# A change to a kernel

A Trainium2 kernel in raw Bass. Each change is traced through the code before it is run; then its result is given, and at the end why.

## The inputs

From the reference program:

~~~python
kernel_name = 'mk_decoder_postln_d1_seqx_r8_2a3434'
~~~

The reference program's inputs, by name, type and shape:

~~~text
x: float32 [4, 256, 256]
ctx_2048: float32 [4, 512, 256]
mask_BxS2_bk0: bool [4, 512]
L0_attn_Wq: float32 [2048, 256]
L0_attn_Wk: float32 [2048, 256]
L0_attn_Wv: float32 [2048, 256]
L0_attn_Wg: float32 [2048, 256]
L0_attn_Wo: float32 [256, 2048]
L0_attn_Ws1: float32 [16, 256]
L0_attn_Ws2: float32 [1024, 16]
L0_attn_bs2: float32 [1024]
L0_attn_g_norm_weight: float32 [128]
L0_ffn_router_weight: float32 [256]
L0_ffn_router_bias: float32 [1]
L0_ffn_w1: float32 [256, 1024]
L0_ffn_b1: float32 [1024]
L0_ffn_w2: float32 [1024, 256]
L0_ffn_b2: float32 [256]
~~~

## The kernel

This version passes the check below. Parts that the changes do not touch are left out, as marked.

~~~python
import numpy as np
import concourse.bass as bass
from concourse import mybir
from contextlib import ExitStack
F32 = mybir.dt.float32
F32R = mybir.dt.float32r
U8 = mybir.dt.uint8
I32 = mybir.dt.int32
ALU = mybir.AluOpType
ACT = mybir.ActivationFunctionType
AX = mybir.AxisListType.X
B, T, D = 4, 256, 256
H, DK, M, R = 16, 128, 64, 16
S2 = 512
DFF = 1024
P = 128
KT = D // P
TT = T // P
PAIRS = H // 2
UNITS = PAIRS * B
MT = S2 // P
FT = DFF // P
CLAMP = 32.0
EPS = 1e-5
NEG = -1e30
C_COS, C_SIN, C_TRI, C_ID, C_ONES, C_ONECOL, C_HALF, C_END = 0, 256, 512, 640, 768, 896, 897, 905
V_GN, V_B1, V_RW, V_RB, V_B2, V_END = 0, 1, 9, 265, 266, 522
W_QK, W_S, W_END = 1024, KT * 1024, KT * 1024 + 128
def decoder_layer(nc, x_tok, x_feat, w_pairs, wo_pairs, ws1, consts, vectors, ctx_feat, ctx_tok,
                  mask, w1, w2, out):
    ctx = ExitStack()
    with ctx:
        def sb(name, shape, dt=F32):
            return ctx.enter_context(nc.sbuf_tensor(name, shape, dt))
        def sem(name):
            return ctx.enter_context(nc.semaphore(name))
# ... lines 37 to 45 left out
        xl = sb("xl", [P, KT, B * T], F32R)
        s1 = sb("s1", [P, B * T], F32R)
        wraw = sb("wraw", [P, W_END])
        wh = sb("wh", [P, KT, 1024], F32R)
# ... lines 50 to 110 left out
        hTh, hTl = (a[:, :, :].rearrange("p k (f t) -> p (k f) t", t=T) for a in (xh, xl))
        x2h, x2l = (s1[:, n * KT * T:(n + 1) * KT * T].rearrange("p (k t) -> p k t", t=T) for n in range(2))
        w2s = rot[:, 0:FT * D].rearrange("p (f d) -> p f d", d=D)
        w2h, w2l = sb("w2h", [P, FT, D], F32R), sb("w2l", [P, FT, D], F32R)
        ps = ctx.enter_context(nc.psum_tensor("ps", [P, 8, 512], F32))
# ... lines 116 to 125 left out
        wv_hi, ws_hi, wo_hi, w_wo = sem("wv_hi"), sem("ws_hi"), sem("wo_hi"), sem("w_wo")
        gn_ok, x0_hi, x_hi, x_ok = sem("gn_ok"), sem("x0_hi"), sem("x_hi"), sem("x_ok")
        ws1_hi, ws1_ok, s1_mm, s1_full, s1_ok = (sem(n) for n in ("ws1_hi", "ws1_ok", "s1_mm", "s1_full", "s1_ok"))
        s1_cp = sem("s1_cp")
        pe_q, pe_k, pe_s, pe_vg, pe_est, pe_c, pe_a, pe_p, pe_qet, pe_w2, pe_o, pe_ogt, pe_wo = (
            sem("pe_" + n) for n in ("q", "k", "s", "vg", "est", "c", "a", "p", "qet", "w2", "o", "ogt", "wo"))
        ac_swq, ac_swk, ac_at, ac_ogh, ac_es, ac_exp, ac_val, ac_qet, ac_th, ac_est, ac_wt, ac_sq = (
            sem("ac_" + n) for n in ("swq", "swk", "at", "ogh", "es", "exp", "val", "qet", "th", "est", "wt", "sq"))
        ve_ss, ve_zs, ve_ze, ve_at, ve_og, ve_qcos, ve_kcos, ve_ok, ve_mx, ve_sc, ve_ogl, ve_qsin = (
# ... lines 135 to 158 left out
        xraw = ctxf[:, 0:2, :, :].rearrange("p b k s -> p (b k s)").rearrange("p (k t) -> p k t", k=KT)
        s1_raw = ctxt[:, 0, :, :].rearrange("p m d -> p (m d)")
        S1_CHUNKS = ((6, slice(0, T)), (6, slice(T, 2 * T)), (7, slice(2 * T, 4 * T)))
        def after(eng, semaphore, count):
            if not isinstance(count, int) or count > 0:
                eng.wait_ge(semaphore, count)
        def over_main(eng, step):
            step(0, 0, 0)
            with eng.Fori(0, PAIRS - 1) as i:
                for b in range(1, B):
                    step(4 * i + b, i, b)
                step(4 * i + 4, i + 1, 0)
            for b in range(1, B):
                step(4 * (PAIRS - 1) + b, PAIRS - 1, b)
        SCORE_BANK, H_BANK = (1, 0), (3, 7, 2, 6)
        OUT_PARTS = [(b, slice(0, TT)) for b in range(B - 1)] + [(B - 1, slice(tt, tt + 1)) for tt in range(TT)]
        def is_last(u):
            return isinstance(u, int) and u == UNITS - 1
        def is_first(u):
            return isinstance(u, int) and u == 0
        def has_next_pair(p):
            return not (isinstance(p, int) and p == PAIRS - 1)
        with nc.Block() as block:
            @block.sync
            def _(sp):
# ... lines 184 to 195 left out
                sp.dma_start(acc[:, :, :], x_tok).then_inc(ld_xt, 16)
                sp.wait_ge(x_ok, 2)
                sp.wait_ge(s1_ok, 2)
                sp.dma_start(ctxf[:, :, :, :], ctx_feat).then_inc(ld_tail, 16)
# ... lines 200 to 215 left out
            def _(pe):
                def passes(o, pairs, first=True, last=True):
                    ops = [x for (ah, al, bh, bl) in pairs for x in ((ah, bh), (ah, bl), (al, bh))]
                    for n, (a, b) in enumerate(ops):
                        mm = pe.matmul(o, a, b, start=first and n == 0, stop=last and n == len(ops) - 1)
                    return mm
                def project_qk(n, p, b):
                    after(pe, ve_qcos, n)
                    after(pe, ac_swq, n)
                    if is_first(n):
                        pe.wait_ge(wq0_ok, 1)
                    elif b == 0:
                        pe.wait_ge(w_qk, p + 1)
                    cols = slice(b * T, (b + 1) * T)
                    for m in range(4):
                        if m == 2:
                            if is_first(n):
                                pe.wait_ge(w_qk, 1)
                            after(pe, ve_kcos, n)
                            after(pe, ac_swk, n)
                            after(pe, ve_enz, n)
                        o = (ps_q if m < 2 else ps_k)[:, (m % 2) * T:(m % 2 + 1) * T]
                        f = slice(m * P, (m + 1) * P)
                        mm = passes(o, [(wh[:, k, f], wl[:, k, f], xh[:, k, cols], xl[:, k, cols]) for k in range(KT)])
                        if m == 1:
                            mm.then_inc(pe_q, 1)
                    mm.then_inc(pe_k, 1)
                def project_vg(n, p, b):
                    after(pe, ac_val, TT * n)
                    after(pe, ac_th, TT * n)
                    after(pe, ve_gate, n)
                    after(pe, ve_og, n - 1)
                    after(pe, ac_sq, n - 1)
                    after(pe, ve_acc, n - 2)
                    if b == 0:
                        pe.wait_ge(w_vg, p + 1)
                    for tt in range(TT):
                        t = slice((b * TT + tt) * P, (b * TT + tt + 1) * P)
                        passes(ps_vg[:, tt, :], [(xh[:, k, t], xl[:, k, t], wh[:, k, W_QK - 512:W_QK], wl[:, k, W_QK - 512:W_QK]) for k in range(KT)]).then_inc(pe_vg, 1)
                def slots(n, p, b):
                    after(pe, ve_sc, n)
                    if b == 0:
                        pe.wait_ge(w_s, p + 1)
                    for tt in range(TT):
                        t = slice((b * TT + tt) * P, (b * TT + tt + 1) * P)
                        mm = pe.matmul(ps_s[:, tt * P:(tt + 1) * P], s1[:, t], ws2[:, :], start=True, stop=True)
                    mm.then_inc(pe_s, 1)
                def slot_sums(n):
                    pe.wait_ge(ac_es, n + 1)
                    after(pe, ac_ogh, n - 1)
                    after(pe, ve_ogl, n - 1)
                    for tt in range(TT):
                        mm = pe.transpose(ps_est[:, tt * P:(tt + 1) * P], es[:, tt, :], ident)
                    mm.then_inc(pe_est, 1)
                    pe.wait_ge(ve_kcos, n + 1)
                    pe.wait_ge(ac_swk, n + 1)
                    pe.wait_ge(ve_esl, n + 1)
                    c1 = ps_c[:, P:2 * P]
                    pe.matmul(ps_c, tri_r[:, 0:P], esh[:, :, :].rearrange("p a m -> p (a m)"), start=True, stop=False)
                    pe.matmul(c1, tri_r[:, P:2 * P], esh[:, 0, :], start=False, stop=False)
                    pe.matmul(c1, tri_r[:, P:2 * P], esl[:, 0, :], start=False, stop=False)
                    pe.matmul(ps_c, tri_r[:, 0:P], esl[:, :, :].rearrange("p a m -> p (a m)"), start=False, stop=True).then_inc(pe_c, 1)
                def scores(u):
                    pe.wait_ge(po_qr, u + 1)
                    pe.wait_ge(po_kr, u + 1)
                    after(pe, ve_wt, 2 * u)
                    for h in range(2):
                        a = h * T
                        pe.matmul(ps_aw[:, h, 0:T], kr[:, a:a + P], qr[:, a:a + T], start=True, stop=True)
                        pe.matmul(ps_aw[:, h, T:T + P], kr[:, a + P:a + T], qr[:, a + P:a + T], start=True, stop=True).then_inc(pe_a, 1)
                def slot_scores(u):
                    pe.wait_ge(ve_at, 2 * u + 2)
                    after(pe, ac_qet, u)
                    for h in range(2):
                        m = slice(h * M, (h + 1) * M)
                        pe.matmul(ps_p[:, h * M:(h + 1) * M], at[:, h, 0:P], es[:, 0, m], start=True, stop=True)
                        pe.matmul(ps_p[:, (2 + h) * M:(3 + h) * M], at[:, h, P:T], es[:, 0, m], start=True, stop=False)
                        mm = pe.matmul(ps_p[:, (2 + h) * M:(3 + h) * M], at[:, h, T:T + P], es[:, 1, m], start=False, stop=True)
                    mm.then_inc(pe_p, 1)
                def turn_probs(u):
                    pe.wait_ge(po_qe, u + 1)
                    for tt in range(TT):
                        mm = pe.transpose(ps_qet[:, tt * P:(tt + 1) * P], qe[:, tt, :], ident)
                    mm.then_inc(pe_qet, 1)
                def token_weights(u, b):
                    pe.wait_ge(ac_qet, u + 1)
                    pe.wait_ge(ac_est, u + 1)
                    if not is_last(u):
                        pe.wait_ge(ve_sc, u + 2)
                    for h in range(2):
                        m = slice(h * M, (h + 1) * M)
                        e = esT[m, b % 2, :]
                        pe.matmul(ps_aw[:, h, 0:T], e[:, 0:P], qeT[m, 0:T], start=True, stop=True)
                        pe.matmul(ps_aw[:, h, T:T + P], e[:, P:T], qeT[m, P:T], start=True, stop=True).then_inc(pe_w2, 1)
                def outputs(u, b):
                    pe.wait_ge(ve_wt, 2 * u + 2)
                    if not is_last(u):
                        pe.wait_ge(ac_val, TT * (u + 2))
                        pe.wait_ge(ac_th, TT * (u + 2))
                        pe.wait_ge(ve_gate, u + 2)
                    for h in range(2):
                        d = slice(h * DK, (h + 1) * DK)
                        v = val[:, b % 2, :, d]
                        pe.matmul(ps_o[:, h * P:(h + 1) * P], wt[:, h, 0:P], v[:, 0, :], start=True, stop=True)
                        pe.matmul(ps_o[:, (2 + h) * P:(3 + h) * P], wt[:, h, P:T], v[:, 0, :], start=True, stop=False)
                        mm = pe.matmul(ps_o[:, (2 + h) * P:(3 + h) * P], wt[:, h, T:T + P], v[:, 1, :], start=False, stop=True)
                    mm.then_inc(pe_o, 1)
                def turn_outputs(u):
                    pe.wait_ge(ve_og, u + 1)
                    if is_last(u):
                        pe.wait_ge(ac_est, u + 1)
                    else:
                        pe.wait_ge(ac_est, u + 2)
                    for g in range(4):
                        mm = pe.transpose(ps_ogt[:, g * P:(g + 1) * P], og[:, g, :], ident)
                    mm.then_inc(pe_ogt, 1)
                def project_out(u, p, b):
                    pe.wait_ge(ac_ogh, u + 1)
                    pe.wait_ge(ve_ogl, u + 1)
                    if b == 0:
                        pe.wait_ge(w_wo, p + 1)
                    if not is_last(u):
                        if isinstance(u, int) and u == UNITS - 2:
                            pe.wait_ge(ac_val, TT * (u + 2))
                            pe.wait_ge(ac_th, TT * (u + 2))
                            pe.wait_ge(ve_gate, u + 2)
                        else:
                            pe.wait_ge(ac_val, TT * (u + 3))
                            pe.wait_ge(ac_th, TT * (u + 3))
                            pe.wait_ge(ve_gate, u + 3)
                    else:
                        pe.wait_ge(ve_acc, u)
                    bank = 4 if is_last(u) else 3
                    for tt in range(TT):
                        mm = passes(ps[:, bank, tt * D:(tt + 1) * D], [(ogh[:, 2 * tt + h, :], ogl[:, 2 * tt + h, :], woh[:, h, :], wol[:, h, :]) for h in range(2)])
                    mm.then_inc(pe_wo, 1)
                def slot_inner(c):
                    bank, t = S1_CHUNKS[c]
                    passes(ps[:, bank, 0:t.stop - t.start], [(ws1h[:, k, :], ws1l[:, k, :], xh[:, k, t], xl[:, k, t]) for k in range(KT)]).then_inc(s1_mm, 1)
                pe.wait_ge(x_ok, 1)
                project_qk(0, 0, 0)
                pe.wait_ge(ws1_ok, 1)
                slot_inner(0)
                pe.wait_ge(ld_con, 16)
                pe.wait_ge(mval_ok, 1)
                pe.matmul(ps[:, 7, 0:B], ones[0:1, :], mval[:, :], start=True, stop=True).then_inc(pe_valid, 1)
                project_vg(0, 0, 0)
                pe.wait_ge(s1_ok, 1)
                slots(0, 0, 0)
                pe.wait_ge(valid_ok, 1)
                slot_sums(0)
                pe.wait_ge(x_ok, 2)
                pe.wait_ge(s1_full, 1)
                slot_inner(1)
                pe.wait_ge(ac_est, 1)
                slot_inner(2)
                def turn_x1(b):
                    pe.wait_ge(t_x1, b + 1)
                    if b == 0:
                        pe.wait_ge(ve_qcos, UNITS)
                    else:
                        pe.wait_ge(t_prob, TT * b)
                    for tt in range(TT):
                        for k in range(KT):
                            mm = pe.transpose(ps[:, 0, (tt * KT + k) * P:(tt * KT + k + 1) * P], acc[:, b * TT + tt, k * P:(k + 1) * P], ident)
                    mm.then_inc(t_x1T, 1)
                def memory_scores(b, tt):
                    pe.wait_ge(t_x1Ts, b + 1)
                    if b == 0 and tt == 0:
                        pe.wait_ge(ve_enz, UNITS)
                        pe.wait_ge(mask_ok, 1)
                    if b > 0:
                        pe.wait_ge(t_prob, TT * b)
                    o = ps[:, SCORE_BANK[tt], :]
                    pe.matmul(o, one_r[:, :], mneg[:, b, :], start=True, stop=False)
                    for k in range(KT):
                        mm = pe.matmul(o, x1T[:, tt, k, :], ctxf[:, b, k, :], start=False, stop=(k == KT - 1))
                    mm.then_inc(t_sc, 1)
                def turn_memory(b):
                    if b == 0:
                        pe.wait_ge(ve_acc, UNITS - 1)
                        pe.wait_ge(ve_wt, 2 * UNITS)
                    for tt in range(TT):
                        pe.wait_ge(t_prob, TT * b + tt + 1)
                        if b > 0 and tt == 0:
                            pe.wait_ge(t_gelu, FT * (b - 1) + 2)
                        if b == 1 and tt == 1:
                            pe.wait_ge(ve_acc, UNITS)
                        if b > 1 and tt == 1:
                            pe.wait_ge(t_x3, b - 1)
                        for m in range(MT):
                            mm = pe.transpose(ps[:, 3 + tt, m * P:(m + 1) * P], prob[:, tt, m * P:(m + 1) * P], ident)
                        mm.then_inc(t_pT, 1)
                def readout(b):
                    for tt in range(TT):
                        pe.wait_ge(t_pTs[tt], b + 1)
                        if tt == 0:
                            after(pe, t_x2p, b)
                        for m in range(MT):
                            mm = pe.matmul(ps[:, 5, tt * D:(tt + 1) * D], probT[:, tt, m, :], ctxt[:, b, m, :], start=(m == 0), stop=(m == MT - 1))
                    mm.then_inc(t_r, 1)
                def turn_x2(b):
                    pe.wait_ge(t_x2, b + 1)
                    for k in range(KT):
                        for tt in range(TT):
                            mm = pe.transpose(ps[:, 6, (k * TT + tt) * P:(k * TT + tt + 1) * P], acc[:, b * TT + tt, k * P:(k + 1) * P], ident)
                    mm.then_inc(t_x2T, 1)
                def hidden(b):
                    pe.wait_ge(t_x2l, b + 1)
                    if b == 0:
                        pe.wait_ge(w1_ok, 2)
                        pe.wait_ge(ve_og, UNITS)
                        pe.wait_ge(ve_ogl, UNITS)
                    for f in range(FT):
                        c = slice(f * P, (f + 1) * P)
                        mm = passes(ps[:, H_BANK[f // 2], (f % 2) * T:(f % 2 + 1) * T],
                               [(w1h[:, k, c], w1l[:, k, c], x2h[:, k, :], x2l[:, k, :]) for k in range(KT)])
                        if f % 2 == 1:
                            mm.then_inc(t_h, 1)
                def down(b, tt, tiles=range(FT)):
                    bank = 5 if b == B - 1 and tt == 0 else 4
                    if bank == 5:
                        pe.wait_ge(t_x2p, B)
                    elif b == B - 1:
                        pe.wait_ge(t_x3, B - 1)
                    if b == 0 and tt == 0:
                        pe.wait_ge(w2_ok, 2)
                    t = slice(tt * P, (tt + 1) * P)
                    for f in tiles:
                        pe.wait_ge(t_hl, (FT * b + f) // 2 + 1)
                        mm = passes(ps[:, bank, tt * D:(tt + 1) * D], [(hTh[:, f, t], hTl[:, f, t], w2h[:, f, :], w2l[:, f, :])],
                                    first=(f == 0), last=(f == FT - 1))
                    if tiles[-1] == FT - 1 and (tt == TT - 1 or b == B - 1):
                        mm.then_inc(t_y, 1)
                def step(u, p, b):
                    nb = (b + 1) % B
                    np_ = p + 1 if b == B - 1 and has_next_pair(p) else p
                    scores(u)
                    if is_last(u):
                        memory_scores(0, 0)
                    else:
                        project_qk(u + 1, np_, nb)
                    slot_scores(u)
                    if not is_first(u):
                        turn_outputs(u - 1)
                    if is_last(u):
                        memory_scores(0, 1)
                    else:
                        if is_first(u):
                            pe.wait_ge(s1_ok, 2)
                        slots(u + 1, np_, nb)
                        project_vg(u + 1, np_, nb)
                    turn_probs(u)
                    if not is_last(u):
                        slot_sums(u + 1)
                    token_weights(u, b)
                    if not is_first(u):
                        project_out(u - 1, p - 1 if b == 0 else p, (b - 1) % B)
                    if b == 2 and not has_next_pair(p):
                        turn_x1(0)
                    outputs(u, b)
                over_main(pe, step)
                turn_memory(0)
                turn_x1(1)
                readout(0)
                turn_outputs(UNITS - 1)
                memory_scores(1, 0)
                memory_scores(1, 1)
                turn_x2(0)
                project_out(UNITS - 1, PAIRS - 1, B - 1)
                for b in range(B - 1):
                    hidden(b)
                    turn_memory(b + 1)
                    if b + 2 < B:
                        turn_x1(b + 2)
                    readout(b + 1)
                    down(b, 0)
                    if b + 2 < B:
                        down(b, 1)
                        turn_x2(b + 1)
                        memory_scores(b + 2, 0)
                        memory_scores(b + 2, 1)
                    else:
                        down(b, 1, range(FT // 2))
                        turn_x2(b + 1)
                        down(b, 1, range(FT // 2, FT))
                hidden(B - 1)
                for f in (range(FT // 2), range(FT // 2, FT)):
                    down(B - 1, 0, f)
                    down(B - 1, 1, f)
            @block.scalar
            def _(act):
                def copy(o, i):
                    return act.activation(o, i, ACT.Copy)
                def swap(n, src, dst, done, ready, used):
                    act.wait_ge(ready, n + 1)
                    after(act, used, n)
                    copy(dst[0:64, :], src[64:128, :])
                    copy(dst[64:128, :], src[0:64, :]).then_inc(done, 1)
                def exp_slots(n):
                    act.wait_ge(ve_sc, n + 1)
                    after(act, pe_p, n)
                    act.activation(es[:, :, :], sc[:, :].rearrange("p (a m) -> p a m", a=TT), ACT.Exp).then_inc(ac_es, 1)
                    after(act, pe_c, n)
                    act.wait_ge(ac_es, n + 1)
                    copy(esh[:, :, :], es[:, :, :]).then_inc(ac_esh, 1)
                def values_and_gates(n, b, tt):
                    if tt == 0:
                        after(act, pe_o, n - 1)
                        after(act, ve_gate, n)
                    act.wait_ge(pe_vg, TT * n + tt + 1)
                    copy(val[:, b % 2, tt, :], ps_vg[:, tt, 0:256]).then_inc(ac_val, 1)
                    act.activation(th[:, tt, :], ps_vg[:, tt, 256:512], ACT.Tanh, scale=0.5).then_inc(ac_th, 1)
                def slots_turned(n, b):
                    act.wait_ge(pe_est, n + 1)
                    after(act, pe_w2, n - 1)
                    copy(esT[:, b % 2, :], ps_est).then_inc(ac_est, 1)
                def off_diagonal(u, dst, ready, used, done):
                    after(act, used, u)
                    for h in range(2):
                        act.wait_ge(ready, 2 * u + h + 1)
                        copy(dst[:, h, P:T], ps_aw[:, h, P:T]).then_inc(done, 1)
                def square(u):
                    act.wait_ge(pe_o, u + 1)
                    after(act, ve_ss, u)
                    act.activation(sq[:, :, :], ps_o.rearrange("p (a d) -> p a d", a=4), ACT.Square).then_inc(ac_sq, 1)
                def outputs_turned(u):
                    act.wait_ge(pe_ogt, u + 1)
                    after(act, pe_wo, u)
                    copy(ogh[:, :, :], ps_ogt.rearrange("p (a d) -> p a d", a=4)).then_inc(ac_ogh, 1)
                def split_qk(p):
                    act.wait_ge(ld_w, 16 * p + 16)
                    after(act, pe_k, 4 * p)
                    c = slice(256 if isinstance(p, int) and p == 0 else 0, 512)
                    copy(wh[:, :, c], raw_tiles[:, :, c]).then_inc(w_hi, 1)
                def split_vg(p):
                    after(act, pe_vg, TT * B * p)
                    copy(wh[:, :, 512:1024], raw_tiles[:, :, 512:1024]).then_inc(wv_hi, 1)
                    after(act, pe_s, 4 * p)
                    copy(ws2[:, :], wraw[:, W_S:W_END]).then_inc(ws_hi, 1)
                def split_wo(p):
                    act.wait_ge(ld_wo, 16 * p + 16)
                    after(act, pe_wo, 4 * p)
                    act.activation(woh[:, :, :], woraw[:, :, :], ACT.Copy, scale=gn[:, 0:1]).then_inc(wo_hi, 1)
                def inner_full(c):
                    bank, t = S1_CHUNKS[c]
                    act.wait_ge(s1_mm, c + 1)
                    act.activation(s1_raw[:, t], ps[:, bank, 0:t.stop - t.start], ACT.Identity,
                                   bias=con[:, C_ONECOL:C_ONECOL + 1]).then_inc(s1_full, 1)
                act.wait_ge(ld_wq0, 16)
                copy(wh[:, :, 0:256], raw_tiles[:, :, 0:256]).then_inc(wq0_hi, 1)
                split_qk(0)
                act.wait_ge(ld_ws1, 16)
                copy(ws1h, ws1_raw).then_inc(ws1_hi, 1)
                act.wait_ge(ld_wv0, 32)
                split_vg(0)
                swap(0, ps_q, swq, ac_swq, pe_q, ve_qsin)
                act.wait_ge(ld_xr, 16)
                copy(xh[:, :, T:B * T], xraw[:, :, T:B * T]).then_inc(x_hi, 1)
                act.wait_ge(ld_con, 16)
                inner_full(0)
                act.wait_ge(s1_full, 1)
                copy(s1[:, 0:T], s1_raw[:, 0:T]).then_inc(s1_cp, 1)
                swap(0, ps_k, swk, ac_swk, ve_kcos, po_ksin)
                values_and_gates(0, 0, 0)
                exp_slots(0)
                values_and_gates(0, 0, 1)
                slots_turned(0, 0)
                inner_full(1)
                inner_full(2)
                act.wait_ge(s1_full, 3)
                copy(s1[:, T:B * T], s1_raw[:, T:B * T]).then_inc(s1_cp, 1)
                def exp_memory(b, tt):
                    act.wait_ge(t_nmax, TT * b + tt + 1)
                    if b > 0:
                        act.wait_ge(t_pT, TT * (b - 1) + tt + 1)
                    act.activation(prob[:, tt, :], ps[:, SCORE_BANK[tt], :], ACT.Exp, bias=nmax[:, b, tt:tt + 1],
                                   scale=float(D) ** -0.5, accum_out=psums[:, b, tt:tt + 1]).then_inc(t_prob, 1)
                def memory_turned(b):
                    act.wait_ge(t_pT, TT * b + 2)
                    after(act, t_r, b)
                    copy(probT[:, 1, :, :], ps[:, 4, :].rearrange("p (m t) -> p m t", m=MT)).then_inc(t_pTs[1], 1)
                def x2_turned(b):
                    act.wait_ge(t_x2T, b + 1)
                    if b == 0:
                        act.wait_ge(pe_s, UNITS)
                    after(act, t_h, FT // 2 * b)
                    copy(x2h, ps[:, 6, :].rearrange("p (k t) -> p k t", k=KT)).then_inc(t_x2h, 1)
                def gelu(b):
                    for f in range(FT):
                        if b == B - 1 and f % 2 == 0 and f > 0:
                            high_h(b, f // 2 - 1)
                        act.wait_ge(t_h, (FT * b + f) // 2 + 1)
                        if f == 0:
                            after(act, t_hl, FT // 2 * b)
                        act.activation(hT[:, f, :], ps[:, H_BANK[f // 2], (f % 2) * T:(f % 2 + 1) * T], ACT.Gelu_apprx_tanh,
                                       bias=vec[:, V_B1 + f:V_B1 + f + 1]).then_inc(t_gelu, 1)
                def high_h(b, j):
                    act.wait_ge(t_gelu, FT * b + 2 * j + 2)
                    if j == 0:
                        after(act, t_y, b)
                        act.wait_ge(pe_vg, TT * UNITS)
                    copy(hTh[:, 2 * j:2 * j + 2, :], hT[:, 2 * j:2 * j + 2, :]).then_inc(t_hh, 1)
                def router(b):
                    act.wait_ge(t_rz, b + 1)
                    act.activation(rt[:, b, :], rz[:, b, :], ACT.Tanh, bias=halfrb[:, 0:1], scale=0.5).then_inc(t_rt, 1)
                def step(u, p, b):
                    nb = (b + 1) % B
                    if not is_first(u):
                        square(u - 1)
                    off_diagonal(u, at, pe_a, pe_p, ac_at)
                    if not is_last(u):
                        swap(u + 1, ps_q, swq, ac_swq, pe_q, ve_qsin)
                        if b == 2 and has_next_pair(p):
                            split_qk(p + 1)
                        swap(u + 1, ps_k, swk, ac_swk, ve_kcos, po_ksin)
                    if not is_first(u):
                        outputs_turned(u - 1)
                    act.wait_ge(po_okm, u + 1)
                    after(act, po_qe, u)
                    after(act, ve_sum, u)
                    act.activation(ee[:, :], okm[:, :], ACT.Exp, scale=float(DK) ** -0.5).then_inc(ac_exp, 1)
                    if not is_last(u):
                        exp_slots(u + 1)
                    if not is_last(u):
                        values_and_gates(u + 1, nb, 0)
                    act.wait_ge(pe_qet, u + 1)
                    after(act, pe_w2, 2 * u)
                    copy(qeT[:, :], ps_qet).then_inc(ac_qet, 1)
                    if is_last(u):
                        exp_memory(0, 0)
                    else:
                        values_and_gates(u + 1, nb, 1)
                        slots_turned(u + 1, nb)
                    off_diagonal(u, wt, pe_w2, pe_o, ac_wt)
                    if is_last(u):
                        exp_memory(0, 1)
                    if b == 2 and has_next_pair(p):
                        split_vg(p + 1)
                    if b == 0:
                        if is_first(u):
                            act.wait_ge(gn_ok, 1)
                        split_wo(p)
                    if b == 2 and not has_next_pair(p):
                        act.wait_ge(ld_tail, 48)
                        act.wait_ge(pe_k, UNITS)
                        copy(w1h[:, :, 0:512], w1raw[:, :, 0:512]).then_inc(w1_hi, 1)
                        act.wait_ge(pe_vg, TT * UNITS)
                        copy(w1h[:, :, 512:1024], w1raw[:, :, 512:1024]).then_inc(w1_hi, 1)
                over_main(act, step)
                square(UNITS - 1)
                memory_turned(0)
                act.wait_ge(ld_w2, 16)
                for half in range(2):
                    f = slice(half * FT // 2, (half + 1) * FT // 2)
                    copy(w2h[:, f, :], w2s[:, f, :]).then_inc(w2_hi, 1)
                outputs_turned(UNITS - 1)
                exp_memory(1, 0)
                x2_turned(0)
                exp_memory(1, 1)
                for b in range(B - 1):
                    gelu(b)
                    memory_turned(b + 1)
                    for j in range(FT // 2):
                        high_h(b, j)
                    router(b)
                    x2_turned(b + 1)
                    if b + 2 < B:
                        exp_memory(b + 2, 0)
                        exp_memory(b + 2, 1)
                router(B - 1)
                gelu(B - 1)
                high_h(B - 1, FT // 2 - 1)
            @block.vector
            def _(ve):
# ... lines 691 to 693 left out
                def heads(a):
                    return a.rearrange("p (h t) -> p h t", h=2)
                def groups(a, n=4):
                    return a.rearrange("p (g m) -> p g m", g=n)
                def diag(a):
                    return a.rearrange("p (c t) -> p c t", c=3)[:, 0:3:2, :]
                def times_cos(n, src, dst, ready, used, done):
                    ve.wait_ge(ready, n + 1)
                    after(ve, used, n)
                    ve.tensor_tensor(heads(dst[:, :]), heads(src), cos2, ALU.mult).then_inc(done, 1)
                def q_times_sin(n):
                    ve.wait_ge(ac_swq, n + 1)
                    after(ve, po_qr, n)
                    ve.tensor_tensor(heads(qsin[:, :]), heads(swq[:, :]), sin2, ALU.mult).then_inc(ve_qsin, 1)
                def causal(u, dst, ready, used, done):
                    after(ve, used, u)
                    for h in range(2):
                        ve.wait_ge(ready, 2 * u + h + 1)
                        ve.tensor_tensor(diag(dst[:, h, :]), diag(ps_aw[:, h, :]), tri2, ALU.mult).then_inc(done, 1)
                def clip(n):
                    ve.wait_ge(pe_s, n + 1)
                    after(ve, ac_es, n)
                    ve.tensor_scalar(sc[:, :], ps_s, CLAMP, -CLAMP, ALU.min, ALU.max).then_inc(ve_sc, 1)
                def low_es(n):
                    ve.wait_ge(ac_esh, n + 1)
                    after(ve, pe_c, n)
                    ve.tensor_tensor(esl[:, :, :], es[:, :, :], esh[:, :, :].bitcast(F32), ALU.subtract).then_inc(ve_esl, 1)
                def gates(n, b):
                    for tt in range(TT):
                        ve.wait_ge(ac_th, TT * n + tt + 1)
                        ins = ve.scalar_tensor_tensor(out=gate[:, b % 2, tt, :], in0=th[:, tt, :], scalar=1.0,
                                                      in1=ps_vg[:, tt, 256:512], op0=ALU.add, op1=ALU.mult)
                    ins.then_inc(ve_gate, 1)
                def inverse_sums(n):
                    ve.wait_ge(pe_c, n + 1)
                    after(ve, po_qe, n)
                    ve.reciprocal(enz[:, :], ps_c).then_inc(ve_enz, 1)
                def mean_square(u):
                    ve.wait_ge(ac_sq, u + 1)
                    after(ve, ve_ze, u)
                    ve.tensor_reduce(ss[:, :], sq[:, :, :], AX, ALU.add).then_inc(ve_ss, 1)
                    ve.wait_ge(ve_sum, u + 1)
                    ve.scalar_tensor_tensor(out=zs[:, :], in0=sume[:, :], scalar=EPS, in1=sume[:, :],
                                            op0=ALU.mult, op1=ALU.mult).then_inc(ve_zs, 1)
                    ve.wait_ge(ve_ss, u + 1)
                    ve.wait_ge(ve_zs, u + 1)
                    after(ve, po_rstd, u)
                    ve.scalar_tensor_tensor(out=ze[:, :], in0=ss[:, :], scalar=1.0 / DK, in1=zs[:, :],
                                            op0=ALU.mult, op1=ALU.add).then_inc(ve_ze, 1)
                def gated(u, b):
                    ve.wait_ge(po_rstd, u + 1)
                    ve.wait_ge(ve_gate, u + 1)
                    after(ve, pe_ogt, u)
                    for g in range(4):
                        mm = ve.scalar_tensor_tensor(
                            out=og[:, g, :], in0=ps_o[:, g * P:(g + 1) * P], scalar=rstd[:, g:g + 1],
                            in1=gate[:, b % 2, g // 2, (g % 2) * DK:(g % 2 + 1) * DK], op0=ALU.mult, op1=ALU.mult)
                    mm.then_inc(ve_og, 1)
                def low_outputs(u):
                    ve.wait_ge(ac_ogh, u + 1)
                    after(ve, pe_wo, u)
                    ve.tensor_tensor(ogl[:, :, :], ps_ogt.rearrange("p (a d) -> p a d", a=4), ogh[:, :, :].bitcast(F32), ALU.subtract).then_inc(ve_ogl, 1)
                def accumulate(u, b):
                    src = ps[:, 4, :] if is_last(u) else ps_wo
                    ve.wait_ge(pe_wo, u + 1)
                    after(ve, ve_acc, u)
                    a = acc[:, b * TT:(b + 1) * TT, :]
                    ve.tensor_tensor(a, src.rearrange("p (a d) -> p a d", a=TT), a, ALU.add).then_inc(ve_acc, 1)
                def low_qk(p):
                    c = slice(256 if isinstance(p, int) and p == 0 else 0, 512)
                    ve.wait_ge(w_hi, p + 1)
                    ve.tensor_tensor(wl[:, :, c], raw_tiles[:, :, c], wh[:, :, c].bitcast(F32), ALU.subtract).then_inc(w_qk, 1)
                def low_ws2(p):
                    ve.wait_ge(ws_hi, p + 1)
                    ve.tensor_tensor(ws2[64:128, :], wraw[64:128, W_S:W_END], ws2[64:128, :].bitcast(F32), ALU.subtract).then_inc(w_s, 1)
                def low_wo(p):
                    ve.wait_ge(wo_hi, p + 1)
                    ve.scalar_tensor_tensor(out=wol[:, :, :], in0=woraw[:, :, :], scalar=gn[:, 0:1], in1=woh[:, :, :].bitcast(F32),
                                            op0=ALU.mult, op1=ALU.subtract).then_inc(w_wo, 1)
                def low_inner(t, n):
                    ve.wait_ge(s1_cp, n)
                    for q in (32, 96):
                        ins = ve.tensor_tensor(s1[q:q + 32, t], s1_raw[q:q + 32, t], s1[q:q + 32, t].bitcast(F32), ALU.subtract)
                    ins.then_inc(s1_ok, 1)
                def low_x(t):
                    ve.tensor_tensor(xl[:, :, t], xraw[:, :, t], xh[:, :, t].bitcast(F32), ALU.subtract).then_inc(x_ok, 1)
                ve.wait_ge(ld_xf, 16)
                ve.tensor_copy(xh[:, :, 0:T], xraw[:, :, 0:T]).then_inc(x0_hi, 1)
                ve.wait_ge(x0_hi, 1)
                low_x(slice(0, T))
                ve.wait_ge(wq0_hi, 1)
                ve.tensor_tensor(wl[:, :, 0:256], raw_tiles[:, :, 0:256], wh[:, :, 0:256].bitcast(F32), ALU.subtract).then_inc(wq0_ok, 1)
                low_qk(0)
                ve.wait_ge(ws1_hi, 1)
                ve.tensor_tensor(ws1l, ws1_raw, ws1h.bitcast(F32), ALU.subtract).then_inc(ws1_ok, 1)
                low_ws2(0)
                ve.wait_ge(ld_mask, 16)
                ve.tensor_reduce(mval[:, :], mrow[:, :, :], AX, ALU.max).then_inc(mval_ok, 1)
                ve.wait_ge(ld_con, 16)
                ve.tensor_copy(tri_r[:, 0:P], tri)
                ve.tensor_copy(tri_r[:, P:2 * P], ones)
                times_cos(0, ps_q, qcos, ac_swq, po_qr, ve_qcos)
                times_cos(0, ps_k, kcos, pe_k, po_kr, ve_kcos)
                low_inner(slice(0, T), 1)
                q_times_sin(0)
                ve.wait_ge(pe_valid, 1)
                ve.tensor_scalar(valid[:, :], ps[:, 7, 0:B], 1.0, None, ALU.min).then_inc(valid_ok, 1)
                clip(0)
                low_es(0)
                ve.wait_ge(x_hi, 1)
                low_x(slice(T, B * T))
                gates(0, 0)
                inverse_sums(0)
                ve.wait_ge(ld_vec, 16)
                ve.tensor_scalar(halfrb[:, :], vec[:, V_RB:V_RB + 1], 0.5, None, ALU.mult)
                ve.tensor_scalar(gn[:, :], vec[:, V_GN:V_GN + 1], 0.5, None, ALU.mult).then_inc(gn_ok, 1)
                ve.wait_ge(ld_xt, 16)
                ve.wait_ge(gn_ok, 1)
                def moments(b, eps, bn, st, mean, var, s_bn, s_st, s_mean, s_var, n=None, tiles=slice(0, TT)):
                    n = b if n is None else n
                    for tt in range(tiles.start, tiles.stop):
                        ins = ve.bn_stats(bn[:, tt, :], acc[:, b * TT + tt, :])
                    ins.then_inc(s_bn, 1)
                    ve.wait_ge(s_bn, n + 1)
                    ve.tensor_tensor(st[:, 0, tiles], bn[:, tiles, 1], bn[:, tiles, 4], ALU.add)
                    ve.tensor_tensor(st[:, 1, tiles], bn[:, tiles, 1], bn[:, tiles, 4], ALU.subtract)
                    ve.tensor_tensor(st[:, 2, tiles], bn[:, tiles, 2], bn[:, tiles, 5], ALU.add).then_inc(s_st, 1)
                    ve.wait_ge(s_st, n + 1)
                    ve.tensor_scalar(mean[:, b, tiles], st[:, 0, tiles], 0.5, None, ALU.mult)
                    ve.scalar_tensor_tensor(out=st[:, 3, tiles], in0=st[:, 1, tiles], scalar=0.25, in1=st[:, 1, tiles], op0=ALU.mult, op1=ALU.mult)
                    ve.tensor_scalar(st[:, 4, tiles], st[:, 2, tiles], 1.0 / D, eps, ALU.mult, ALU.add).then_inc(s_mean, 1)
                    ve.wait_ge(s_mean, n + 1)
                    ve.tensor_tensor(var[:, b, tiles], st[:, 3, tiles], st[:, 4, tiles], ALU.add).then_inc(s_var, 1)
                def normalise(b, dst, mean, root, s_root, s_out, n=None, tiles=slice(0, TT)):
                    ve.wait_ge(s_root, (b if n is None else n) + 1)
                    for tt in range(tiles.start, tiles.stop):
                        ins = ve.tensor_scalar(dst(tt), acc[:, b * TT + tt, :], mean[:, b, tt:tt + 1], root[:, b, tt:tt + 1], ALU.subtract, ALU.mult)
                    ins.then_inc(s_out, 1)
                def in_place(b):
                    return lambda tt: acc[:, b * TT + tt, :]
                def moments_x1(b):
                    ve.wait_ge(ve_acc, UNITS - B + b + 1)
                    moments(b, EPS, bn1, st1, mean1, var1, t_bn1, t_st1, t_mean1, t_var1)
                def norm_x1(b):
                    normalise(b, in_place(b), mean1, root1, t_root1, t_x1)
                def x1_turned(b):
                    ve.wait_ge(t_x1T, b + 1)
                    after(ve, t_sc, TT * b)
                    ve.tensor_copy(x1T[:, :, :, :], ps[:, 0, :].rearrange("p (a k t) -> p a k t", a=TT, k=KT)).then_inc(t_x1Ts, 1)
                def max_memory(b, tt):
                    ve.wait_ge(t_sc, TT * b + tt + 1)
                    ve.tensor_reduce(smax[:, b, tt:tt + 1], ps[:, SCORE_BANK[tt], :], AX, ALU.max).then_inc(t_max, 1)
                    ve.wait_ge(t_max, TT * b + tt + 1)
                    ve.tensor_scalar(nmax[:, b, tt:tt + 1], smax[:, b, tt:tt + 1], -float(D) ** -0.5, None, ALU.mult).then_inc(t_nmax, 1)
                def memory_turned(b):
                    ve.wait_ge(t_pT, TT * b + 1)
                    after(ve, t_r, b)
                    ve.tensor_copy(probT[:, 0, :, :], ps[:, 3, :].rearrange("p (m t) -> p m t", m=MT)).then_inc(t_pTs[0], 1)
                    ve.wait_ge(t_prob, TT * b + TT)
                    ve.reciprocal(pinv[:, b, :], psums[:, b, :]).then_inc(t_pinv, 1)
                    ve.wait_ge(t_pinv, b + 1)
                    ve.tensor_scalar(pval[:, b, :], pinv[:, b, :], valid[:, b:b + 1], None, ALU.mult).then_inc(t_pval, 1)
                def add_memory(b):
                    ve.wait_ge(t_r, b + 1)
                    ve.wait_ge(t_pval, b + 1)
                    for tt in range(TT):
                        ins = ve.scalar_tensor_tensor(out=acc[:, b * TT + tt, :], in0=ps[:, 5, tt * D:(tt + 1) * D], scalar=pval[:, b, tt:tt + 1],
                                                      in1=acc[:, b * TT + tt, :], op0=ALU.mult, op1=ALU.add)
                    ins.then_inc(t_x2p, 1)
                    ve.wait_ge(t_x2p, b + 1)
                    moments(b, EPS, bn2, st2, mean2, var2, t_bn2, t_st2, t_mean2, t_var2)
                def norm_x2(b):
                    normalise(b, in_place(b), mean2, root2, t_root2, t_x2)
                def router(b):
                    ve.wait_ge(t_x2, b + 1)
                    ve.tensor_tensor(rprod[:, :, :], acc[:, b * TT:(b + 1) * TT, :], vec[:, V_RW:V_RW + D].unsqueeze(1).broadcast_to([P, TT, D]), ALU.mult).then_inc(t_rprod, 1)
                    ve.wait_ge(t_rprod, b + 1)
                    ve.tensor_reduce(rz[:, b, :], rprod[:, :, :], AX, ALU.add).then_inc(t_rz, 1)
                def low_x2(b):
                    ve.wait_ge(t_x2h, b + 1)
                    ve.tensor_tensor(x2l, ps[:, 6, :].rearrange("p (k t) -> p k t", k=KT), x2h.bitcast(F32),
                                     ALU.subtract).then_inc(t_x2l, 1)
                def low_h(b, j):
                    ve.wait_ge(t_hh, FT // 2 * b + j + 1)
                    if j == 0:
                        after(ve, t_y, b)
                    ve.tensor_tensor(hTl[:, 2 * j:2 * j + 2, :], hT[:, 2 * j:2 * j + 2, :], hTh[:, 2 * j:2 * j + 2, :].bitcast(F32),
                                     ALU.subtract).then_inc(t_hl, 1)
                def router_weight(b):
                    ve.wait_ge(t_rt, b + 1)
                    ve.tensor_scalar(rw[:, b, :], rt[:, b, :], 0.25, 0.25, ALU.mult, ALU.add).then_inc(t_rw, 1)
                    ve.wait_ge(t_rw, b + 1)
                    ve.wait_ge(t_x2l, b + 1)
                    for tt in range(TT):
                        a = acc[:, b * TT + tt, :]
                        ins = ve.scalar_tensor_tensor(out=a, in0=vec[:, V_B2:V_B2 + D], scalar=rw[:, b, tt:tt + 1], in1=a, op0=ALU.mult, op1=ALU.add)
                    ins.then_inc(t_yb, 1)
                def add_ffn(n):
                    b, tiles = OUT_PARTS[n]
                    ve.wait_ge(t_y, n + 1)
                    ve.wait_ge(t_yb, b + 1)
                    for tt in range(tiles.start, tiles.stop):
                        bank, a = 5 if b == B - 1 and tt == 0 else 4, acc[:, b * TT + tt, :]
                        ins = ve.scalar_tensor_tensor(out=a, in0=ps[:, bank, tt * D:(tt + 1) * D], scalar=rw[:, b, tt:tt + 1], in1=a, op0=ALU.mult, op1=ALU.add)
                    ins.then_inc(t_x3, 1)
                def moments_x3(n):
                    b, tiles = OUT_PARTS[n]
                    ve.wait_ge(t_x3, n + 1)
                    moments(b, EPS / 4, bn3, st3, mean3, var3, t_bn3, t_st3, t_mean3, t_var3, n, tiles)
                def norm_out(n):
                    b, tiles = OUT_PARTS[n]
                    normalise(b, in_place(b), mean3, root3, t_root3, t_out, n, tiles)
                def step(u, p, b):
                    nb = (b + 1) % B
                    if not is_first(u):
                        mean_square(u - 1)
                    causal(u, at, ac_at, pe_p, ve_at)
                    if is_first(u):
                        low_inner(slice(T, B * T), 2)
                    if not is_first(u):
                        gated(u - 1, (b - 1) % B)
                    if not is_last(u):
# ... lines 916 to 923 left out
                    if not is_last(u):
                        clip(u + 1)
                    if not is_first(u):
                        low_outputs(u - 1)
                    if not is_last(u):
# ... lines 929 to 950 left out
                    if b == 2 and has_next_pair(p):
                        low_ws2(p + 1)
                    if not is_first(u):
                        accumulate(u - 1, (b - 1) % B)
                    if b == 0:
                        low_wo(p)
                    if is_first(u):
                        ve.tensor_scalar(mneg[:, :, :], mrow[:, :, :].bitcast(U8), -NEG, NEG, ALU.mult, ALU.add)
                        ve.tensor_copy(one_r[:, :], ones[0:1, :]).then_inc(mask_ok, 1)
# ... lines 960 to 1008 left out
            def _(po):
                sin2 = sin.unsqueeze(1).broadcast_to([P, 2, T])
                def rotate(n):
                    po.wait_ge(ac_swk, n + 1)
                    after(po, po_kr, n)
                    po.tensor_tensor(ksin[:, :].rearrange("p (h t) -> p h t", h=2), swk[:, :].rearrange("p (h t) -> p h t", h=2), sin2, ALU.mult).then_inc(po_ksin, 1)
                    po.wait_ge(ve_qcos, n + 1)
                    po.wait_ge(ve_qsin, n + 1)
                    after(po, pe_a, n)
                    po.tensor_tensor(qr[:, :], qcos[:, :], qsin[:, :], ALU.add).then_inc(po_qr, 1)
                    po.wait_ge(ve_kcos, n + 1)
                    po.wait_ge(po_ksin, n + 1)
                    po.tensor_tensor(kr[:, :], kcos[:, :], ksin[:, :], ALU.add).then_inc(po_kr, 1)
                def inverse_root(u):
                    po.wait_ge(ve_ze, u + 1)
                    after(po, ve_og, u)
                    po.tensor_tensor(rstd[:, :], ze[:, :], con[:, C_HALF:C_HALF + 4], ALU.pow).then_inc(po_rstd, 1)
                def low_vg(p):
                    po.wait_ge(wv_hi, p + 1)
                    po.tensor_tensor(wl[:, :, 512:1024], raw_tiles[:, :, 512:1024],
                                     wh[:, :, 512:1024].bitcast(F32), ALU.subtract).then_inc(w_vg, 1)
# ... lines 1030 to 1032 left out
                def step(u, p, b):
                    if not is_first(u):
                        inverse_root(u - 1)
                    po.wait_ge(ve_mx, u + 1)
# ... lines 1037 to 1051 left out
                def low_w1(half):
                    c = slice(half * 512, (half + 1) * 512)
                    po.wait_ge(w1_hi, half + 1)
                    po.tensor_tensor(w1l[:, :, c], w1raw[:, :, c], w1h[:, :, c].bitcast(F32), ALU.subtract).then_inc(w1_ok, 1)
                def root(b, var, out_root, ready, done, n=None, tiles=slice(0, TT)):
                    po.wait_ge(ready, (b if n is None else n) + 1)
                    po.tensor_tensor(out_root[:, b, tiles], var[:, b, tiles], con[:, C_HALF:C_HALF + TT][:, tiles], ALU.pow).then_inc(done, 1)
                over_main(po, step)
                def low_w2(half):
                    f = slice(half * FT // 2, (half + 1) * FT // 2)
                    po.wait_ge(w2_hi, half + 1)
                    po.tensor_tensor(w2l[:, f, :], w2s[:, f, :], w2h[:, f, :].bitcast(F32), ALU.subtract).then_inc(w2_ok, 1)
# ... lines 1064 to 1076 left out
def _constants():
    inv_freq = (np.float32(1.0) / np.float32(10000.0) ** (np.arange(0, DK, 2, dtype=np.float32) / np.float32(DK))).astype(np.float32)
    ang = (inv_freq[:, None] * np.arange(T, dtype=np.float32)[None, :]).astype(np.float32).astype(np.float64)
    con = np.zeros((P, C_END), np.float32)
    con[:, C_COS:C_COS + T] = np.concatenate([np.cos(ang), np.cos(ang)], 0)
    con[:, C_SIN:C_SIN + T] = np.concatenate([-np.sin(ang), np.sin(ang)], 0)
    con[:, C_TRI:C_TRI + P] = np.triu(np.ones((P, P)))
    con[:, C_ID:C_ID + P] = np.eye(P)
    con[:, C_ONES:C_ONES + P] = 1.0
    con[R::32, C_ONECOL] = 1.0
    con[:, C_HALF:C_HALF + 8] = -0.5
    return con
def kernel(x, ctx_2048, mask_BxS2_bk0, L0_attn_Wq, L0_attn_Wk, L0_attn_Wv, L0_attn_Wg, L0_attn_Wo, L0_attn_Ws1,
# ... lines 1090 to 1095 left out
    def by_partition(a, tiles):
        return a.reshape(tiles, P, -1).transpose(1, 0, 2)
# ... lines 1098 to 1128 left out
    aps = [nc.dram_tensor(n, a.shape, mybir.dt.from_np(a.dtype), kind="ExternalInput").ap() for n, a in arrays.items()]
    out = nc.dram_tensor("out", (P, B, TT, D), F32, kind="ExternalOutput").ap()
# ... lines 1131 to 1134 left out
~~~

## The check

Each version is built for the chip and then run in the instruction-level simulator with its race detector on. The run must end, and the outputs must be finite and agree with the reference within bounds. A version can fail by a data race, a semaphore race, a deadlock, NaN or inf, wrong values, a read of memory that it has not written, or a refusal by the build. The simulator fills memory that was never written with NaN and refuses most reads of bytes that still belong to an earlier tile.

## Change 1, to the kernel above

~~~diff
--- before.py
+++ after.py
@@ -364,11 +364,6 @@
                 slots(0, 0, 0)
                 pe.wait_ge(valid_ok, 1)
                 slot_sums(0)
-                pe.wait_ge(x_ok, 2)
-                pe.wait_ge(s1_full, 1)
-                slot_inner(1)
-                pe.wait_ge(ac_est, 1)
-                slot_inner(2)
                 def turn_x1(b):
                     pe.wait_ge(t_x1, b + 1)
                     if b == 0:
@@ -451,6 +446,12 @@
                     nb = (b + 1) % B
                     np_ = p + 1 if b == B - 1 and has_next_pair(p) else p
                     scores(u)
+                    if is_first(u):
+                        pe.wait_ge(x_ok, 2)
+                        pe.wait_ge(s1_full, 1)
+                        slot_inner(1)
+                        pe.wait_ge(ac_est, 1)
+                        slot_inner(2)
                     if is_last(u):
                         memory_scores(0, 0)
                     else:
@@ -581,10 +582,6 @@
                 exp_slots(0)
                 values_and_gates(0, 0, 1)
                 slots_turned(0, 0)
-                inner_full(1)
-                inner_full(2)
-                act.wait_ge(s1_full, 3)
-                copy(s1[:, T:B * T], s1_raw[:, T:B * T]).then_inc(s1_cp, 1)
                 def exp_memory(b, tt):
                     act.wait_ge(t_nmax, TT * b + tt + 1)
                     if b > 0:
@@ -624,6 +621,11 @@
                     if not is_first(u):
                         square(u - 1)
                     off_diagonal(u, at, pe_a, pe_p, ac_at)
+                    if is_first(u):
+                        inner_full(1)
+                        inner_full(2)
+                        act.wait_ge(s1_full, 3)
+                        copy(s1[:, T:B * T], s1_raw[:, T:B * T]).then_inc(s1_cp, 1)
                     if not is_last(u):
                         swap(u + 1, ps_q, swq, ac_swq, pe_q, ve_qsin)
                         if b == 2 and has_next_pair(p):
@@ -794,14 +796,14 @@
                 ve.tensor_copy(tri_r[:, P:2 * P], ones)
                 times_cos(0, ps_q, qcos, ac_swq, po_qr, ve_qcos)
                 times_cos(0, ps_k, kcos, pe_k, po_kr, ve_kcos)
+                ve.wait_ge(x_hi, 1)
+                low_x(slice(T, B * T))
                 low_inner(slice(0, T), 1)
                 q_times_sin(0)
                 ve.wait_ge(pe_valid, 1)
                 ve.tensor_scalar(valid[:, :], ps[:, 7, 0:B], 1.0, None, ALU.min).then_inc(valid_ok, 1)
                 clip(0)
                 low_es(0)
-                ve.wait_ge(x_hi, 1)
-                low_x(slice(T, B * T))
                 gates(0, 0)
                 inverse_sums(0)
                 ve.wait_ge(ld_vec, 16)
~~~

### Trace

1. Hunks in order.
 - PE prologue: `slot_inner(1)` and `slot_inner(2)` go, with the waits `x_ok` 2, `s1_full` 1 and `ac_est` 1.
 - PE `step`: the same five lines return under `is_first(u)`, after `scores(u)`. They write PSUM banks 6 and 7.
 - ACT prologue: `inner_full(1)`, `inner_full(2)`, the wait `s1_full` 3 and the copy into `s1[:, T:]` with `s1_cp` go.
 - ACT `step`: these return after `off_diagonal(u, at, ...)`.
 - VE prologue: `ve.wait_ge(x_hi, 1)` and `low_x(slice(T, B * T))` rise above `low_inner(slice(0, T), 1)`. They touch xl, xraw, xh and `x_ok`.

2. Does the VE move close a cycle? `low_x` waits for `x_hi` 1. ACT issues that copy after `swap(0, ps_q, ...)` and before `inner_full(0)`. The swap needs `pe_q` 1, from `project_qk(0)`, whose needs are `x_ok` 1, `wq0_ok` and `w_qk` 1, all incremented earlier on VE. `low_inner(…, 1)` already needed `s1_cp` 1, which ACT issues after the x_hi copy, so `x_hi` was already an ancestor at that point. VE gains no new dependency that could lock it.

3. Does the early `low_x` overwrite anything in use? It writes `xl[:, :, T:]`. The `project_qk(0)`, `slot_inner(0)` and `project_vg(0)` calls read columns 0 to T only. The waits on `x_ok` are 1 for columns 0:T and 2 for the rest. Both increments come from VE instructions, in the order low_x(0:T), low_x(T:). SP overwrites ctxf only after `x_ok` 2 and `s1_ok` 2. This hunk closes.

4. Does the moved chunk sequence hang? PE at u=0: `scores(0)` waits for `po_qr` 1 and `po_kr` 1. These rest on qcos, qsin, kcos and ksin from the prologue. `swap(0, ps_k, ...)` on ACT follows only chunk 0. PE then waits for `x_ok` 2 (VE prologue), `s1_full` 1 (`inner_full(0)`) and `ac_est` 1 (`slots_turned(0, 0)`, still in the ACT prologue, needing `pe_est` 1 from `slot_sums(0)`). All arrive. ACT at u=0: `off_diagonal` waits for `pe_a` 1 and 2 from `scores(0)`, then `inner_full(1)` for `s1_mm` 2 and `inner_full(2)` for `s1_mm` 3. PE issues both before `project_qk(1)`. VE runs `causal(0)`, then `low_inner(…, 2)` on `s1_cp` 2. No cycle appears.

5. Does s1 still arrive before its readers? `slots(1)` follows `pe.wait_ge(s1_ok, 2)`, which follows `s1_cp` 2. `s1_raw[:, T:]` is written by `inner_full(1)` and `inner_full(2)`, and the copy waits for `s1_full` 3. `project_qk(1)` and `project_vg(1)` read x columns T:2T after `x_ok` 2. This holds.

6. Which buffers live in banks 6 and 7? The `ps_*` bindings are in left-out lines, so the printed uses must place them.
 - `turn_x1` takes bank 0 after `ve_qcos` UNITS, so ps_q is bank 0. `memory_scores` takes bank 1 after `ve_enz` UNITS, so ps_k and ps_c are bank 1. Each `project_qk` half fills 2*T = 512 columns.
 - ps_vg takes two full banks, shared with ps_o and ps_wo by the waits in `project_vg`. `project_out` names bank 3 as ps_wo, and `hidden` waits for `ve_og` before bank 2.
 - ps_aw has two heads of T+P = 384 columns. A 256-column output cannot cross a bank, so each head sits in its own bank. Those are banks 4 and 5 by the `ve_wt` wait in `turn_memory` (bank 4) and the last `project_out` in bank 4. Each leaves 128 columns.
 - ps_est and ps_ogt are bank 7: chunk 2 waits for `ac_est`, and the valid product in bank 7 precedes `slot_sums(0)` by `valid_ok`. ps_ogt needs 512 columns, a full bank.
 - ps_s has 256 columns and ps_p has 4*M = 256. Their contiguous ranges do not fit the 128 free columns of banks 4 and 5.

7. Could ps_p instead share one of the full banks? `slot_scores(u)` waits only for `ve_at` and `ac_qet`. It comes straight after `project_qk(u+1)` has filled banks 0 and 1, with no wait for that bank's readers, so those banks are excluded. `turn_outputs(u-1)` fills bank 7 right after it without waiting for a reader of ps_p, so bank 7 is excluded too. For banks 2 and 3, `project_vg(u+1)` overwrites ps_vg with no wait on the ps_p consumers of unit u, while `turn_probs(u)` comes after. ps_p is therefore in bank 6 beside ps_s, 512 columns in all.

8. What ordered chunk 1's read of bank 6 against `slot_scores(0)` before the change? ACT ran `inner_full(1)`, `inner_full(2)`, then `off_diagonal(0, at, ...)` with `ac_at` 1 and 2. VE's `causal(0)` waits for `ac_at` 1 and 2 and gives `ve_at` 1 and 2. PE's `slot_scores(0)` waits through `pe.wait_ge(ve_at, 2)`. The chain went from the ACT reads of bank 6 to `ac_at`, to `ve_at`, to the PE write.

9. Is the chain intact after the change? ACT now increments `ac_at` 1 and 2 first and reads `ps[:, 6, 0:256]` in `inner_full(1)` afterwards, so `ve_at` 2 no longer implies that read. The other PE waits between `slot_inner(1)` and `slot_scores(0)` are:
 - `ac_est` 1: ACT prologue, before the read.
 - In `project_qk(1)`: `ve_qcos` 1, `ac_swq` 1, `ve_kcos` 1, `ac_swk` 1 and `ve_enz` 1, all from prologue work. With b=1 there is no w_qk wait.
 - In `slot_scores(0)`: `ve_at` 2; `after(pe, ac_qet, 0)` gives none.
 None carries `s1_full` 2. PE may write ps_p in bank 6 with nothing ordering it after ACT's read. If the columns coincide it is a write over unread data. If they are disjoint it is still a same-bank, same-quadrant access by two engines, which the Trainium skill's PSUM page calls a collision whatever the address.

10. Does elapsed time close it? PE must issue `slot_inner(2)` and the 24 matmuls of `project_qk(1)`, while ACT needs one 256-column activation. The read is likely finished in practice, but that is duration, not a semaphore edge.

11. Is bank 7 exposed likewise? `inner_full(2)` reads bank 7. The next bank-7 writer is `slot_sums(1)`, behind `ac_es` 2, which ACT issues after `inner_full(2)`. `turn_outputs(0)` comes in step 1. `slots(1)` into bank 6 is behind `s1_ok` 2. These stay ordered.

12. Weighing: no deadlock and no missing producer were found. The one fault is the lost order between `inner_full(1)` reading bank 6 and `slot_scores(0)` writing it, caused by `ac_at` now preceding the read. The bank of ps_p is inferred from the printed waits and column counts, so some doubt remains. The forecast is a data race reported on bank 6 in unit 0.

Verdict before the run: it fails with a data race (chance of passing: 14 in 100).

### Result

The version failed with a data race.

~~~text
PsumBankConflict: PSUM bank conflict (core 0): PE WRITE(ps) and the earlier Activation READ(ps) both use PSUM bank 6, partitions 0-31, and nothing orders them: the earlier instruction is Activation instruction #22 and engine PE is only synchronized with Activation instructions through #21.
Prior Instruction I-1797 : ACT Activation wait:S[s1_mm]>=2 out=[dt.float32@ctxt_set+256:[[4096, 128], [1, 256]]] in=[dt.float32@ps_set+3072:[[4096, 128], [1, 256]], dt.float32@con_set+896:[[905, 128], [1, 1]], 1, 0] func=ActivationFunctionType.Identity  update:S[s1_full]++1
Current Instruction I-221 :  PE Matmult wait:S[ve_at]>=2 out=[dt.float32@ps_set+3072:[[4096, 128], [1, 64]]] in=[dt.float32@es_set:[[256, 128], [1, 64]], dt.float32@at_set:[[768, 128], [1, 128]]] start_tensor_calc=True stop_tensor_calc=True tile_size=(128, 128) tile_position=(0, 0) 
~~~

## Trying a fix

Step 9 found it: I-221, behind `ve_at` 2, is the first matmul of `slot_scores(0)` in bank 6. I-1797, Activation #22, is `inner_full(1)`, now after the `ac_at` increments that synchronize PE through #21. PE needs `s1_full` 2 before that write; bank 7 stays ordered.

~~~diff
--- before.py
+++ after.py
@@ -286,4 +286,6 @@
                 def slot_scores(u):
                     pe.wait_ge(ve_at, 2 * u + 2)
+                    if is_first(u):
+                        pe.wait_ge(s1_full, 2)
                     after(pe, ac_qet, u)
                     for h in range(2):
~~~

`s1_full` 2 is incremented by the very read that the message names, so the bank 6 write now follows it. ACT needs only `s1_mm` 2 for it, which PE issued before `project_qk(1)`, so no cycle forms. The uncounted third increment follows the second on ACT. The remaining risk is a buffer in the left-out lines that shares bytes with the operands of the delayed chunks and is rewritten in unit 0. That risk looks small. Chance of passing: 88 in 100.

The patched version passed the check.

The run confirms that ordering `slot_scores(0)` after the bank 6 read is enough for the check, and that no cycle or second fault shows there; the patched version was not run on a chip. It cures the fault and adds no order beyond that read, giving up the matmuls' freedom to start before it. "ACT needs only `s1_mm` 2" is false: `off_diagonal(0)` first needs `pe_a` 2, already issued by `scores(0)`. The shared-buffer risk was a guess at left-out lines.

## Why change 1 failed

Two engines that use one PSUM bank in the same quadrant of 32 partitions must be ordered, whichever columns they touch; the message names bank 6 and partitions 0-31. Before the change, ACT read bank 6 ahead of `off_diagonal(0)`, so `ac_at` 2, then `ve_at` 2 and `pe.wait_ge(ve_at, 2 * u + 2)` carried the read to PE.

For a chip, the Trainium skill's PSUM page says a TensorE write overlapping a ScalarE read in one bank and quadrant raises `PSUM_COLLISION` and can return wrong data. The missing order is real; whether the two overlap in time was not run.

The trace in hindsight. Step 9 decided it, on the chain set out in step 8. The placing of ps_s is false: step 7 puts ps_s beside ps_p in bank 6, and step 11 repeats it for `slots(1)`. `slots(u+1)` follows `slot_scores(u)` with no wait for the readers of ps_p, the same test by which step 7 excluded other banks, so the two cannot share a bank. The wait for `ve_sc` u+2 in `token_weights` points to ps_s sharing a bank with ps_aw, at other times; step 6 looked only for free columns. The fault does not depend on this.

Steps 6 and 7 inferred the bank of ps_p because its binding is left out; the message confirms bank 6 and shows that the columns coincide from column 0, settling step 9's either-or. Step 10's timing remark stays not run.

Step 3 did not test the effect on ps_s of raising `low_x` above `clip(0)`: `x_ok` 2 no longer follows that read. `slot_sums(0)` still waits for `ac_es` 1, which needs `ve_sc` 1, so `slot_inner(1)` stays ordered after it, whichever bank holds ps_s. The patched version passed, so the check shows no second fault.

To carry over. When a PSUM read moves later on its engine past a semaphore increment, check whether that increment was what ordered the read before another engine's next write to the bank, and whether any other wait still carries it.
